# A change to a kernel

A Trainium2 kernel in raw Bass. Each change is traced through the code before it is run; then its result is given, and at the end why.

## The inputs

From the reference program:

~~~python
kernel_name = 'mk_adaln_ffn_d2_seqx_r4_e2e80c'
~~~

The reference program's inputs, by name, type and shape:

~~~text
x: float32 [32, 64, 1024]
cond_512: float32 [32, 128]
L0_cond_weights: float32 [4, 64, 64, 3]
L0_cond_biases: float32 [4, 64]
L0_cond_mod_w: float32 [4, 64, 128]
L0_cond_mod_b: float32 [4, 64]
L0_ffn_A: float32 [64, 16, 1024]
L0_ffn_B: float32 [64, 1024, 16]
L0_ffn_Wr: float32 [64, 1024]
L1_cond_weights: float32 [4, 64, 64, 3]
L1_cond_biases: float32 [4, 64]
L1_cond_mod_w: float32 [4, 64, 128]
L1_cond_mod_b: float32 [4, 64]
L1_ffn_qweight: int32 [128, 1024]
L1_ffn_scales: float32 [1024, 1]
L1_ffn_zeros: float32 [1024, 1]
L1_ffn_bias: float32 [1024]
~~~

## The kernel

This version passes the check below. Parts that the changes do not touch are left out, as marked.

~~~python
from contextlib import ExitStack
import numpy as np
import concourse.bass as bass
import concourse.mybir as mybir
F32 = mybir.dt.float32
F32R = mybir.dt.float32r
I32 = mybir.dt.int32
ALU = mybir.AluOpType
ACT = mybir.ActivationFunctionType
AX = mybir.AxisListType
class Buffers:
    pass
B, C, D = 32, 64, 1024
STYLE = 128
P = 128
NPAIR = B // 2
H = D // 2
# ... lines 18 to 22 left out
KT = D // P
# ... lines 24 to 30 left out
SLOTS = 3
FIRST, END = NPAIR, 2 * NPAIR
def program(nc, t):
    with ExitStack() as outer:
# ... lines 35 to 53 left out
        x_scratch = nc.dram_tensor("x_after_first", [NPAIR, P, D], F32, kind="Internal").ap()
        S = Buffers()
        S.link = sem("link")
        S.edges_clear = sem("edges_clear")
        S.edges_loaded = sem("edges_loaded")
        S.edges_copied = sem("edges_copied")
        S.ident_ready = sem("ident_ready")
        S.eps_ready = sem("eps_ready")
        S.pool_link = sem("pool_link")
        S.style_loaded, S.taps_loaded, S.cols_loaded = sem("style_loaded"), sem("taps_loaded"), sem("cols_loaded")
        S.w1_loaded, S.f3_loaded, S.w2_loaded = sem("w1_loaded"), sem("f3_loaded"), sem("w2_loaded")
        S.down_loaded, S.up_loaded, S.turn_loaded = sem("down_loaded"), sem("up_loaded"), sem("turn_loaded")
        S.down_blurred, S.up_blurred, S.turn_blurred = sem("down_blurred"), sem("up_blurred"), sem("turn_blurred")
        S.hi = {g: sem(f"hi_{g}") for g in ("w1", "f3", "f2", "turn", "w2", "down")}
        S.lo = {g: sem(f"lo_{g}") for g in ("w1", "f3", "f2", "turn", "w2", "down")}
        S.down_ready = sem("down_ready")
        S.scale2_ready, S.scale3_ready, S.demod_ready = sem("scale2_ready"), sem("scale3_ready"), sem("demod_ready")
        S.a_hi_ready, S.a_lo_ready = sem("a_hi_ready"), sem("a_lo_ready")
        S.style_done = sem("style_done")
        S.style_sq_ready = sem("style_sq_ready")
        S.style_tab_ready = sem("style_tab_ready")
        S.pads_ready = sem("pads_ready")
        S.data_pads, S.differences = sem("data_pads"), sem("differences")
        S.middle_done, S.middle_scaled = sem("middle_done"), sem("middle_scaled")
        S.blank_ready = sem("blank_ready")
        S.tiles_cleared = sem("tiles_cleared")
        S.wide_down = sem("wide_down")
        S.sides_cleared = sem("sides_cleared")
        S.down_wide = sem("down_wide")
        S.three_ready = sem("three_ready")
        S.head_blurred = {g: sem(f"head_blurred_{g}") for g in ("down", "f2", "turn")}
        S.squares_done = sem("squares_done")
        S.tables_ready = sem("tables_ready")
        S.inner_done = sem("inner_done")
        S.inner_ready = sem("inner_ready")
        S.root_ready = sem("root_ready")
        S.bias4_ready = sem("bias4_ready")
        S.edge_ready = sem("edge_ready")
        S.edge_done = sem("edge_done")
        S.edges_done = sem("edges_done")
        S.fold3_done = sem("fold3_done")
        S.fold_in_hi = sem("fold_in_hi")
        S.fold_in_ready = sem("fold_in_ready")
        S.fold3_ready = sem("fold3_ready")
        S.fold2_done = sem("fold2_done")
        S.fold3_hi = sem("fold3_hi")
        S.fold2_ready = sem("fold2_ready")
        S.fold2_lo = sem("fold2_lo")
        S.cond_done = sem("cond_done")
        S.cond_out = sem("cond_out")
        S.fold2_hi = sem("fold2_hi")
        S.xin_loaded0 = sem("xin_loaded0")
        S.xin_loaded1 = sem("xin_loaded1")
        S.layer1_done = sem("layer1_done")
        S.xin_hi = sem("xin_hi")
        S.xin_split = sem("xin_split")
        S.cond_ready = sem("cond_ready")
        S.layer1_scaled = sem("layer1_scaled")
        S.layer1_hi = sem("layer1_hi")
        S.layer1_ready = sem("layer1_ready")
        S.turned = sem("turned")
        S.xt_hi = sem("xt_hi")
        S.xt_ready = sem("xt_ready")
        S.x1_ready = sem("x1_ready")
        S.hidden_done = sem("hidden_done")
        S.gated = sem("gated")
        S.gated_turned = sem("gated_turned")
        S.hgt_ready = sem("hgt_ready")
        S.out_done = sem("out_done")
        S.top_max = sem("top_max")
        S.exp_ready = sem("exp_ready")
        S.hgt_hi = sem("hgt_hi")
        S.tail = sem("tail")
        S.res_loaded = sem("res_loaded")
        S.slot_loaded = [sem(f"slot_loaded{k}") for k in range(SLOTS)]
        S.rowsum_read = sem("rowsum_read")
        S.zeros_added = sem("zeros_added")
        S.biased = sem("biased")
        S.y_ready = sem("y_ready")
        S.x1_stored = sem("x1_stored")
        S.quant_loaded = sem("quant_loaded")
        S.consts_loaded = sem("consts_loaded")
        S.ident_clear = sem("ident_clear")
        S.ones_ready = sem("ones_ready")
        S.y_stored = sem("y_stored")
        S.last_stored = sem("last_stored")
        S.quant_ready = sem("quant_ready")
        S.nibble_ready = sem("nibble_ready")
        S.b_hi_ready = sem("b_hi_ready")
        S.b_lo_ready = sem("b_lo_ready")
        S.a_loaded = [sem(f"a_loaded{k}") for k in range(KT)]
        S.b_loaded = [sem(f"b_loaded{k}") for k in range(KT)]
# ... lines 146 to 210 left out
        def edge_loads(sp, s, samples):
            src = x_scratch.rearrange("p (two c) (f j) -> c (p two) f j", two=2, f=2)[:, samples, :, :]
            with nc.allow_non_contiguous_dma(reason="a few words of each row"):
                sp.dma_start(s.x_edge[0:C, 0, samples, 0:4], src[:, :, 0, 0:4]).then_inc(S.edges_loaded, 16)
                sp.dma_start(s.x_edge[C:P, 0, samples, 1:4], src[:, :, 1, 0:3]).then_inc(S.edges_loaded, 16)
                sp.dma_start(s.x_edge[0:C, 1, samples, 0:3], src[:, :, 0, H - 3:H]).then_inc(S.edges_loaded, 16)
                sp.dma_start(s.x_edge[C:P, 1, samples, 0:4], src[:, :, 1, H - 4:H]).then_inc(S.edges_loaded, 16)
        EDGES_LOADED = (16, 16 + 4 * 16)
        def edge_copies(v, s, bufs):
            v.wait_ge(S.x1_ready, 2 * NPAIR + 1)
            v.wait_ge(S.edges_clear, 1)
            for two in range(2):
                n = B - 2 + two
                rows = bufs.res[two * C:(two + 1) * C, :].rearrange("c (f j) -> c f j", f=2)
# ... lines 225 to 276 left out
        def act_root(act, L, s):
# ... lines 278 to 280 left out
            nc.scalar.activation(s.root[:, :], tables_ps[L][:, 256:256 + LAYERS * B], ACT.Sqrt, bias=eps_col[:, 0:1],
# ... lines 282 to 352 left out
        def plain_edge_vector(v, L, s, step):
            V = nc.vector
            lo_half, hi_half = slice(0, C), slice(C, P)
            def wide(tab, like, rows=slice(0, P)):
                return tab[rows, :].unsqueeze(1).broadcast_to([rows.stop - rows.start, like, B])
# ... lines 358 to 372 left out
            if step == 1:
# ... lines 374 to 376 left out
                for side, rows, src, dst in ((0, lo_half, slice(0, 3), slice(0, 3)), (0, hi_half, slice(0, 2), slice(1, 3)),
                                             (1, lo_half, slice(1, 3), slice(0, 2)), (1, hi_half, slice(0, 3), slice(0, 3))):
                    last = V.tensor_tensor(s.edge[1][rows, side, dst, :], s.scaled[rows, side, src, :], wide(bias1, src.stop - src.start, rows), ALU.add)
                last.then_inc(S.edge_ready, 1)
            if step == 2:
# ... lines 382 to 385 left out
                for m, side, rows, src, dst in ((0, 0, lo_half, slice(0, 2), slice(0, 3, 2)), (0, 0, hi_half, slice(0, 1), slice(2, 3)),
                                                (0, 1, lo_half, slice(1, 2), slice(1, 2)), (0, 1, hi_half, slice(0, 2), slice(1, 4, 2)),
                                                (1, 0, slice(0, P), slice(0, 2), slice(1, 4, 2)), (1, 1, slice(0, P), slice(0, 2), slice(0, 3, 2))):
                    last = V.tensor_tensor(s.edge[2][rows, side, dst, :], s.turned[rows, m, side, src, :], wide(s.bias2, len(range(4)[src]), rows), ALU.add)
                link(v, last)
                V.tensor_tensor(s.edge[2][lo_half, 0, 0, :], s.edge[2][lo_half, 0, 0, :], s.edge2[lo_half, :], ALU.add)
                V.tensor_tensor(s.edge[2][hi_half, 1, 3, :], s.edge[2][hi_half, 1, 3, :], s.edge2[hi_half, :], ALU.add).then_inc(S.edge_ready, 1)
            if step == 3:
                v.wait_ge(S.edge_done, 4 * L + 3)
                link(v, V.scalar_tensor_tensor(out=six(s.scaled), in0=blocks(prod_ps[0], 6), scalar=SCALE, in1=wide(scale3, 6), op0=ALU.mult, op1=ALU.mult))
                V.tensor_tensor(six(s.edge[1]), six(s.scaled), wide(s.bias3, 6), ALU.add).then_inc(S.edge_ready, 1)
            if step == 4:
                v.wait_ge(S.edge_done, 4 * L + 4)
                link(v, V.tensor_tensor(cond_edge[:, :, :], blocks(prod_ps[1], 2), wide(demod_tab[:, 3, :], 2), ALU.mult))
                V.tensor_scalar(cond_edge[:, :, :], cond_edge[:, :, :], bias_of(s, 3), None, ALU.add).then_inc(S.edges_done, 1)
# ... lines 401 to 416 left out
        def blur_down(pool, L, s):
# ... lines 418 to 421 left out
            G.tensor_tensor(s.down[:, 1:4:2, :], s.down_three[:, 0:4:3, :], s.down_raw[:, 1:3, :], ALU.add)
            pool_link(pool, G.tensor_tensor(s.down_sum[:, :, :], s.down_three[:, 1:3, :], s.down_raw[:, 0:4:3, :], ALU.add))
            G.tensor_tensor(s.down[:, 2, :], s.down_sum[:, 0, :], s.down_sum[:, 1, :], ALU.add).then_inc(S.down_blurred, 1)
        def blur_up(pool, L, s):
# ... lines 426 to 428 left out
            G.tensor_tensor(s.up_sum[:, 0, :], s.up[:, 3, :], s.up[:, 1, :], ALU.add)
            pool_link(pool, G.tensor_tensor(s.up_sum[:, 1, :], s.up[:, 2, :], s.up[:, 4, :], ALU.add))
            pool_link(pool, G.tensor_scalar(s.up_sum[:, :, :], s.up_sum[:, :, :], 3.0, None, ALU.mult))
            G.tensor_tensor(s.up[:, 2:4, :], s.up_sum[:, :, :], s.up[:, 2:4, :], ALU.add).then_inc(S.up_blurred, 1)
        def blur_turn(pool, L, s):
# ... lines 434 to 437 left out
            G.tensor_tensor(s.turn_out[:, :, :], z(0), z(3), ALU.add)
            pool_link(pool, G.tensor_tensor(s.turn_in[:, :, :], z(1), z(2), ALU.add))
            pool_link(pool, G.tensor_scalar(s.turn_in[:, :, :], s.turn_in[:, :, :], 3.0, None, ALU.mult))
            for tile, (first, second) in enumerate(TURN_TILES):
                two = slice(first, second + 1, second - first) if second > first else slice(first, second - 1 if second else None, second - first)
                last = G.tensor_tensor(s.turn[:, 2 * tile:2 * tile + 2, :], s.turn_in[:, two, :], s.turn_out[:, two, :], ALU.add)
            last.then_inc(S.turn_blurred, 1)
        def sums_vector(v, L, s):
            V = nc.vector
            v.wait_ge(S.taps_loaded, 16 * (L + 1))
            if L:
                link(v, V.tensor_reduce(s.wsum_T[C:P, 2:4, 0, :], s.taps[C:P, :, :, :], AX.X, ALU.add))
            link(v, V.tensor_tensor(s.squares[:, :, :, :], s.taps[:, :, :, :], s.taps[:, :, :, :], ALU.mult))
            link(v, V.tensor_reduce(s.wsum_T[:, 0:2, 0, :], s.squares[:, :, :, :], AX.X, ALU.add))
# ... lines 452 to 454 left out
        def tap_sums_vector(v, s):
            V = nc.vector
            link(v, V.tensor_reduce(s.wsum_T[C:P, 2:4, 0, :], s.taps[C:P, :, :, :], AX.X, ALU.add))
            V.tensor_copy(s.wsum_T[C:P, 2:4, 1, :], s.wsum_T[C:P, 2:4, 0, :])
        def style_vector(v, L, s):
# ... lines 460 to 462 left out
            for l in range(LAYERS):
                last = V.tensor_scalar(style_tab[:, l, :], tables_ps[L][:, 64 + l * B:64 + (l + 1) * B], mod_b(s, l), None, ALU.add)
# ... lines 465 to 475 left out
        def demod_vector(v, L, s, layers):
# ... lines 477 to 480 left out
            V.tensor_scalar(var, tables_ps[L][:, 256 + cols.start:256 + cols.stop], SCALE * SCALE, EPS, ALU.mult, ALU.add)
# ... lines 482 to 484 left out
            link(v, V.tensor_scalar(newton, newton, -0.5, 1.5, ALU.mult, ALU.add))
# ... lines 486 to 508 left out
        def inner_vector(v, L, s, step):
            V = nc.vector
            v.wait_ge(S.inner_done, 2 * L + step + 1)
            if step == 0:
                link(v, V.tensor_tensor(s.inner[:, :], inner_ps[L][:, 0:B], scale3[:, :], ALU.mult))
                V.scalar_tensor_tensor(out=s.inner[:, :], in0=s.inner[:, :], scalar=SCALE, in1=s.bias3[:, :], op0=ALU.mult, op1=ALU.add).then_inc(S.inner_ready, 1)
            else:
                link(v, V.scalar_tensor_tensor(out=bias4[:, :], in0=inner_ps[L][:, B:2 * B], scalar=SCALE, in1=demod_tab[:, 3, :], op0=ALU.mult, op1=ALU.mult))
                V.tensor_scalar(bias4[:, :], bias4[:, :], bias_of(s, 3), None, ALU.add).then_inc(S.bias4_ready, 1)
        def at(tab, c, a, bufs):
            n = 2 * c + a - bufs.first_sample
            return tab[:, n:n + 1] if isinstance(n, int) else tab[:, bass.ds(n, 1)]
# ... lines 521 to 551 left out
        def act_fold_start(act, c, bufs, first=False):
# ... lines 553 to 555 left out
            if not first or bufs.first_sample:
                act.wait_ge(S.fold3_done, c)
                act.nop(nofuse=True)
# ... lines 559 to 580 left out
        def act_fold3(act, c, bufs, first=False):
# ... lines 582 to 586 left out
            act.nop(nofuse=True)
# ... lines 588 to 636 left out
        def act_split(act, c, a, bufs, first=False):
# ... lines 638 to 642 left out
            act.nop(nofuse=True)
            nc.scalar.activation(bufs.x_hi[a][:, :], x_in[a][:, :], ACT.Identity, scale=at(style_tab[:, 0, :], c, a, bufs)).then_inc(S.xin_hi, 1)
        def dve_split(v, c, a, bufs, first=False):
# ... lines 646 to 648 left out
            src = x_in[a][:, :]
            sc = at(style_tab[:, 0, :], c, a, bufs)
            v.wait_ge(S.xin_hi, 2 * c + a + 1)
            nc.vector.scalar_tensor_tensor(out=bufs.x_lo[a][:, :], in0=src, scalar=sc, in1=bufs.x_hi[a][:, :].bitcast(F32),
# ... lines 653 to 661 left out
        def act_layer1(act, c, a, bufs):
            act.wait_ge(S.layer1_done, 2 * c + a + 1)
            act.nop(nofuse=True)
            ps, hi = conv_ps[a], bufs.h_hi[a]
            nc.scalar.activation(ps[:, :], ps[:, :], ACT.Identity, bias=at(bias1, c, a, bufs), scale=at(scale1, c, a, bufs)).then_inc(S.layer1_scaled, 1)
# ... lines 667 to 680 left out
        def act_cond(act, c, a, bufs):
            act.wait_ge(S.cond_done, 2 * c + a + 1)
            act.nop(nofuse=True)
            nc.scalar.activation(bufs.cond[:, a, 1:H - 1], conv_ps[a][:, 1:H - 1], ACT.Identity, bias=at(bias4, c, a, bufs),
# ... lines 685 to 692 left out
        def act_layer1_parity(act, c, a, bufs):
            act.wait_ge(S.layer1_done, 2 * c + a + 1)
            act.nop(nofuse=True)
            data = bufs.data[a]
            for rows, parity, first in ((slice(0, C), 1, EVEN + 1), (slice(0, C), 0, ODD), (slice(C, P), 0, EVEN + 1), (slice(C, P), 1, ODD + 1)):
                last = nc.scalar.activation(data[rows, first:first + HALF], conv_ps[a][rows, parity:H:2], ACT.Identity,
                                            bias=at(bias1, c, a, bufs)[rows], scale=at(scale1, c, a, bufs)[rows])
# ... lines 700 to 717 left out
        def act_fold2_whole(act, c, bufs):
            act.wait_ge(S.fold2_done, c + 1)
            act.nop(nofuse=True)
# ... lines 721 to 729 left out
        def dve_filter_sums(v, c, bufs):
# ... lines 731 to 733 left out
            nc.vector.tensor_tensor(flat(whole[:, E_PAIRS:E_PAIRS + 2, :, :]), flat(whole[:, 0:E_PAIRS:2, :, :]), flat(whole[:, 1:E_PAIRS:2, :, :]),
                                    ALU.add).then_inc(S.fold2_lo, 1)
        def act_filters(act, c, bufs):
            act.wait_ge(S.fold2_hi, 2 * c + 1)
            act.wait_ge(S.cond_done, 2 * c)
            act.nop(nofuse=True)
# ... lines 740 to 761 left out
        def act_middle(act, c, a, bufs):
            act.wait_ge(S.middle_done, 2 * c + a + 1 - bufs.plain_samples)
            act.nop(nofuse=True)
            nc.scalar.activation(bufs.data[a][:, 0:HALF], fold_ps[a][:, 0:HALF], ACT.Identity, bias=at(bias4, c, a, bufs),
                                 scale=at(demod_tab[:, LAYERS - 1, :], c, a, bufs)).then_inc(S.middle_scaled, 1)
        def dve_join(v, c, a, bufs):
            v.wait_ge(S.cond_done, 2 * c + a + 1)
            v.wait_ge(S.middle_scaled, 2 * c + a + 1)
            v.nop(nofuse=True)
            nc.vector.scalar_tensor_tensor(out=bufs.cond[:, a, :].rearrange("p (t two) -> p two t", two=2), in0=conv_ps[a][:, :].rearrange("p (two t) -> p two t", two=2),
                                           scalar=at(demod_tab[:, LAYERS - 1, :], c, a, bufs), in1=bufs.data[a][:, 0:HALF].unsqueeze(1).broadcast_to([P, 2, HALF]),
                                           op0=ALU.mult, op1=ALU.add).then_inc(S.cond_out, 1)
        def act_ends(act, c, a, bufs):
            n = 2 * c + a - bufs.first_sample
            ends = cond_edge[:, :, n:n + 1] if isinstance(n, int) else cond_edge[:, :, bass.ds(n, 1)]
# ... lines 777 to 854 left out
            last.then_inc(S.out_done, 1)
        def pe_adapter_out(pe, f, bufs, n):
            pe.wait_ge(S.hgt_ready, 2 * f + 2)
            cols = slice(n * 512, (n + 1) * 512)
            for k in range(KT):
                nc.tensor.matmul(prod_ps[n][:, :], bufs.xt_hi[:, k, :], bufs.b_hi[:, k, cols], start=(k == 0), stop=False)
                nc.tensor.matmul(prod_ps[n][:, :], bufs.xt_hi[:, k, :], bufs.b_lo[:, k, cols], start=False, stop=False)
                last = nc.tensor.matmul(prod_ps[n][:, :], bufs.xt_lo[:, k, :], bufs.b_hi[:, k, cols], start=False, stop=(k == KT - 1))
            last.then_inc(S.out_done, 1)
        def act_exp(act, f, bufs):
            act.wait_ge(S.top_max, f + 1)
            nc.scalar.activation(bufs.gate_exp[:, :], bufs.scores[:, :], ACT.Exp, bias=bufs.neg_max[:, 0:1]).then_inc(S.exp_ready, 1)
        def act_gated_turn(act, f, bufs):
            for n in range(2):
                act.wait_ge(S.gated_turned, 2 * f + n + 1)
                nc.scalar.activation(bufs.xt_hi[:, 4 * n:4 * n + 4, :], turn_ps[n][:, :].rearrange("p (k o) -> p k o", k=4),
                                     ACT.Identity).then_inc(S.hgt_hi, 1)
        TOP_STEPS = 9
        def dve_route(v, f, bufs):
            V = nc.vector
            n = [0]
            def step(ins):
                n[0] += 1
                ins.then_inc(S.tail, 1)
                v.wait_ge(S.tail, TOP_STEPS * f + n[0])
                v.nop(nofuse=True)
            v.wait_ge(S.hidden_done, 3 * f + 1)
            step(V.tensor_copy(bufs.scores[:, :], hidden_ps[0][:, 0:NE]))
            step(V.max(bufs.top[:, 0:8], bufs.scores[:, :]))
            V.tensor_scalar(bufs.neg_max[:, :], bufs.top[:, 0:1], -1.0, None, ALU.mult).then_inc(S.top_max, 1)
            step(V.match_replace(bufs.rest[:, :], bufs.top[:, 0:8], bufs.scores[:, :], LOWEST))
            step(V.max(bufs.top[:, 8:16], bufs.rest[:, :]))
            step(V.match_replace(bufs.rest2[:, :], bufs.top[:, 8:16], bufs.rest[:, :], LOWEST))
            step(V.tensor_tensor(bufs.chosen[:, :], bufs.rest2[:, :], bufs.scores[:, :], ALU.is_lt))
            v.wait_ge(S.exp_ready, f + 1)
            step(V.tensor_tensor(bufs.gate[:, :], bufs.gate_exp[:, :], bufs.chosen[:, :], ALU.mult))
            step(V.tensor_reduce(bufs.norm[:, 0:1], bufs.gate[:, :], AX.X, ALU.add))
            step(V.reciprocal(bufs.norm[:, 1:2], bufs.norm[:, 0:1]))
            V.tensor_scalar(bufs.norm[:, 2:3], bufs.norm[:, 1:2], LORA_SCALE, None, ALU.mult)
        def dve_gate(v, f, n, bufs):
            v.wait_ge(S.hidden_done, 3 * f + n + 1)
            by_rank = lambda ap: ap.rearrange("p (r k) -> p r k", k=NE)
            first, end = max(GROUPS[n][0], NE), GROUPS[n][1]
            shift = GROUPS[n][0]
            nc.vector.tensor_tensor(by_rank(bufs.gated[:, first - NE:end - NE]), by_rank(hidden_ps[n][:, first - shift:end - shift]),
                                    bufs.gate[:, :].unsqueeze(1).broadcast_to([P, (end - first) // NE, NE]), ALU.mult).then_inc(S.gated, 1)
        def dve_gated_turn(v, f, bufs):
            for n in range(2):
                v.wait_ge(S.hgt_hi, 2 * f + n + 1)
                low(bufs.xt_lo[:, 4 * n:4 * n + 4, :], turn_ps[n][:, :].rearrange("p (k o) -> p k o", k=4),
                    bufs.xt_hi[:, 4 * n:4 * n + 4, :]).then_inc(S.hgt_ready, 1)
        def dve_first_residual(v, f, bufs):
            v.wait_ge(S.res_loaded, 16 * (f + 1))
            for n in range(2):
                cols = slice(n * 512, (n + 1) * 512)
                v.wait_ge(S.out_done, 2 * f + n + 1)
                nc.vector.scalar_tensor_tensor(out=bufs.res[:, cols], in0=prod_ps[n][:, :], scalar=bufs.norm[:, 2:3], in1=bufs.res[:, cols],
                                               op0=ALU.mult, op1=ALU.add).then_inc(S.x1_ready, 1)
        def evicted(f, n=0):
            return 2 * NPAIR + 3 * (f - NPAIR) + n + 1
        def pe_quant(pe, f, n, bufs, apart=False):
            if n == 0:
                pe.wait_ge(S.xt_ready, 2 * f + 2)
            if n == 0 or apart:
                pe.wait_ge(S.x1_ready, evicted(f - 1, n + 1) if apart else evicted(f))
            cols = slice(n * QCOLS, (n + 1) * QCOLS)
            out = (conv_ps[0] if apart and n == 2 else hidden_ps[n])[:, 0:QCOLS]
            for k in range(KT):
                nc.tensor.matmul(out, bufs.xt_hi[:, k, :], bufs.quant[:, k, cols], start=(k == 0), stop=False)
                last = nc.tensor.matmul(out, bufs.xt_lo[:, k, :], bufs.quant[:, k, cols], start=False, stop=(k == KT - 1))
            last.then_inc(S.out_done, 1)
        def dve_second_residual(v, f, bufs, apart=False, last=False, parts=(0, 1, 2), whole=True):
# ... lines 927 to 933 stand in the diff
                cols = thirds[n]
                ps = conv_ps[0] if apart and n == 2 else hidden_ps[n]
                if n:
                    v.wait_ge(S.out_done, evicted(f, n))
                nc.vector.tensor_tensor(bufs.scaled[:, cols], ps[:, QCOLS - (cols.stop - cols.start):QCOLS], bufs.scales[:, cols], ALU.mult).then_inc(S.x1_ready, 1)
                if n == 0:
                    v.wait_ge(S.rowsum_read, g + 2)
                    nc.vector.scalar_tensor_tensor(out=bufs.res[:, :], in0=bufs.zeros[:, :], scalar=bufs.neg_sum[:, 0:1], in1=bufs.res[:, :],
                                                   op0=ALU.mult, op1=ALU.add).then_inc(S.zeros_added, 1)
                    if last:
                        v.wait_ge(S.zeros_added, g + 1)
                if last:
                    v.wait_ge(S.x1_ready, evicted(f, n + 1))
                    nc.vector.tensor_tensor(bufs.res[:, cols], bufs.res[:, cols], bufs.scaled[:, cols], ALU.add).then_inc(S.y_ready, 1)
            if not last and whole:
                v.wait_ge(S.zeros_added, g + 1)
                v.wait_ge(S.x1_ready, evicted(f, 3))
                nc.vector.tensor_tensor(bufs.res[:, :], bufs.res[:, :], bufs.scaled[:, :], ALU.add).then_inc(S.y_ready, 1)
        set0, set1 = Buffers(), Buffers()
        conv = Buffers()
        conv_buffers(conv)
        level0 = ExitStack()
        buf0 = level_buffers(conv, 0)
        T0 = lambda n, s, d=F32: tensor(level0, n, s, d)
        buf0.a_hi = T0("a_hi", [P, KT, NE + KR], F32R)
        with ExitStack() as stage:
            a_raw = tensor(stage, "a_raw", [P, KT, NE + KR], F32)
        buf0.a_lo = T0("a_lo", [P, KT, NE + KR], F32R)
        buf0.scores, buf0.rest, buf0.rest2 = T0("scores", [P, NE]), T0("rest", [P, NE]), T0("rest2", [P, NE])
        buf0.chosen = buf0.rest
        buf0.gate_exp, buf0.gate, buf0.top = T0("gate_exp", [P, NE]), T0("gate", [P, NE]), T0("top", [P, 2 * 8])
        buf0.neg_max, buf0.norm = T0("neg_max", [P, 1]), T0("norm", [P, 3])
        buf0.cond = T0("cond0", [P, 2, H])
        late = ExitStack()
        setup_kept(late, 0, set0)
        setup_edges(late, 0, set0)
        late.close()
        buf0.b_hi = T0("b_hi", [P, KT, D], F32R)
        with ExitStack() as stage:
            setup_inputs(stage, 0, set0)
            setup_down(stage, 0, set0)
            setup_up(stage, 0, set0)
            setup_turn(stage, 0, set0)
        with ExitStack() as stage:
            b_raw = tensor(stage, "b_raw", [P, KT, D], F32)
        buf0.b_lo = T0("b_lo", [P, KT, D], F32R)
        buf0.xt, buf0.res = T0("xt0", [P, KT, 2, P], F32R), T0("res0", [P, D])
        buf0.xt_hi, buf0.xt_lo = buf0.xt[:, :, 0, :], buf0.xt[:, :, 1, :]
        with ExitStack() as stage:
            R = lambda n, s: tensor(stage, n, s, F32R)
            buf0.sum_hi, buf0.sum_lo = R("sum_hi", [P, 2, 2, P]), R("sum_lo", [P, 2, 2, P])
            buf0.right_hi, buf0.right_lo = [R(f"right_hi{a}", [P, SPAN]) for a in range(2)], [R(f"right_lo{a}", [P, SPAN]) for a in range(2)]
        setup_inputs(level0, 1, set1)
        setup_kept(level0, 1, set1)
        blank = buf0.res[:, 0:P]
        buf0.gated = buf0.cond[:, :, :].rearrange("p a h -> p (a h)")
        level0.close()
        level1 = ExitStack()
        T1 = lambda n, s, d=F32: tensor(level1, n, s, d)
        buf1 = [level_buffers(conv, 1) for _ in range(SLOTS)]
        for n in (1, 2):
            buf1[n].cond = T1(f"cond1{n}", [P, 2, H])
        setup_edges(level1, 1, set1)
        packed = T1("packed", [P, D], I32)
        with ExitStack() as stage:
            setup_turn(stage, 1, set1)
# ... lines 1000 to 1008 stand in the diff
            b.xt_hi, b.xt_lo = T1(f"xt_hi1{n}", [P, KT, P], F32R), T1(f"xt_lo1{n}", [P, KT, P], F32R)
        data1, whole1 = [T1(f"data1{a}", [P, DATA]) for a in range(2)], T1("whole1", [P, E_PAIRS + 2, 2, P])
        for b in buf1:
            b.data, b.whole = data1, whole1
            b.sum_hi, b.sum_lo, b.right_hi, b.right_lo = buf0.sum_hi, buf0.sum_lo, buf0.right_hi, buf0.right_lo
        level1.close()
        def act_chunks(act, first, end, loaded, raw, hi, ready):
            for k in range(first, end):
                act.wait_ge(loaded[k], 16)
                nc.scalar.activation(hi[:, k, :], raw[:, k, :], ACT.Identity).then_inc(ready, 1)
        def act_a(act, first, end):
            act_chunks(act, first, end, S.a_loaded, a_raw, buf0.a_hi, S.a_hi_ready)
        def act_b(act, first, end):
            act_chunks(act, first, end, S.b_loaded, b_raw, buf0.b_hi, S.b_hi_ready)
        def dve_a(v, first, end):
            for k in range(first, end):
                v.wait_ge(S.a_hi_ready, k + 1)
                low(buf0.a_lo[:, k, :], a_raw[:, k, :], buf0.a_hi[:, k, :]).then_inc(S.a_lo_ready, 1)
        def dve_b(v, first, end):
            for k in range(first, end):
                v.wait_ge(S.b_hi_ready, k + 1)
                low(buf0.b_lo[:, k, :], b_raw[:, k, :], buf0.b_hi[:, k, :]).then_inc(S.b_lo_ready, 1)
        def dve_nibbles(v, first, end):
            for k in range(first, end):
                if k >= 2:
                    v.wait_ge(S.quant_ready, k - 1)
                nc.vector.tensor_scalar(nibble[k % 2][:, :], packed[:, :], 4 * k, 15, ALU.logical_shift_right, ALU.bitwise_and).then_inc(S.nibble_ready, 1)
        def act_nibbles(act, first, end):
            for k in range(first, end):
                act.wait_ge(S.nibble_ready, k + 1)
                nc.scalar.activation(quant[:, k, ONES:], nibble[k % 2][:, :], ACT.Identity).then_inc(S.quant_ready, 1)
        def sp_sample(sp, pair, a):
            rows = pair[a * C:(a + 1) * C, :]
            done = (S.xin_loaded0, S.xin_loaded1)[a]
            sp.dma_start(x_in[a][0:C, 0:H], rows[:, 0:H]).then_inc(done, 16)
            sp.dma_start(x_in[a][C:P, 1:H + 1], rows[:, H:D]).then_inc(done, 16)
        def sp_load(sp, c, first):
            for a in range(2):
                sp_sample(sp, x_pairs[c] if first else x_scratch[c - NPAIR], a)
        block = outer.enter_context(nc.Block())
        @block.sync
        def _(sp):
            sp.dma_start(set0.head[:, :], t["L0_head"]).then_inc(S.style_loaded, 16)
            sp.dma_start(set0.taps[:, :, :, :], t["L0_taps"]).then_inc(S.taps_loaded, 16)
            sp.dma_start(set0.cols[:, :], t["L0_cols"]).then_inc(S.cols_loaded, 16)
            sp.dma_start(set0.down_raw[:, :, :], t["L0_down"]).then_inc(S.down_loaded, 16)
            sp.dma_start(set0.x_edge[:, :, :, :], t["x_edge"]).then_inc(S.edges_loaded, 16)
            sp.dma_start(set0.w1_raw[:, :], t["L0_w1"]).then_inc(S.w1_loaded, 16)
            sp_sample(sp, x_pairs[0], 0)
            sp.dma_start(set0.f3_raw[:, :], t["L0_f3"]).then_inc(S.f3_loaded, 16)
            sp.dma_start(set0.up[:, 1:5, :], t["L0_up"]).then_inc(S.up_loaded, 16)
            sp_sample(sp, x_pairs[0], 1)
            edge_weight_loads(sp, 0, set0)
            for k in range(KT):
                sp.dma_start(a_raw[:, k, :], t["adapter_in"][:, k, :]).then_inc(S.a_loaded[k], 16)
            sp.wait_ge(S.xin_split, 2)
            sp_load(sp, 1, True)
            sp.wait_ge(S.style_done, 1)
            sp.wait_ge(S.demod_ready, 1)
            sp.wait_ge(S.turn_blurred, 1)
            sp.wait_ge(S.edge_done, 1)
            for group in FOLD_GROUPS:
                sp.wait_ge(S.lo[group], 1)
            for k in range(KT):
                sp.dma_start(b_raw[:, k, :], t["adapter_out"][:, k, :]).then_inc(S.b_loaded[k], 16)
            with sp.Fori(1, NPAIR - 1) as i:
                sp.wait_ge(S.xin_split, 2 * i + 2)
                sp_load(sp, i + 1, True)
            sp.wait_ge(S.cond_done, 2 * (NPAIR - 1))
            first_loads(sp, 1, set1)
            sp.dma_start(set1.f3_raw[:, :], t["L1_f3"]).then_inc(S.f3_loaded, 16)
            sp.dma_start(set1.cols[:, :], t["L1_cols"]).then_inc(S.cols_loaded, 16)
            sp.wait_ge(S.xin_split, 2 * NPAIR)
            sp.wait_ge(S.x1_stored, 16)
            sp_load(sp, NPAIR, False)
            sp.wait_ge(S.fold2_done, NPAIR)
            sp.dma_start(set1.down_raw[:, :, :], t["L1_down"]).then_inc(S.down_loaded, 16)
            sp.dma_start(set1.up[:, 1:5, :], t["L1_up"]).then_inc(S.up_loaded, 16)
            sp.wait_ge(S.xin_split, 2 * NPAIR + 2)
            sp_load(sp, NPAIR + 1, False)
            sp.wait_ge(S.hidden_done, 3 * NPAIR)
            sp.dma_start(set1.turn_raw[:, 3:8, :], t["L1_turn"]).then_inc(S.turn_loaded, 16)
            sp.dma_start(packed[:, :], t["L1_ffn_qweight"]).then_inc(S.quant_loaded, 16)
            sp.dma_start(set1.w2_raw[:, :], t["L1_w2"]).then_inc(S.w2_loaded, 16)
            sp.wait_ge(S.edges_clear, 1)
            sp.wait_ge(S.x1_stored, 16 * (NPAIR - 1))
            edge_loads(sp, set1, slice(0, B - 2))
            sp.wait_ge(S.xin_split, 2 * NPAIR + 4)
# ... lines 1097 to 1103 stand in the diff
                sp_load(sp, i + 1, False)
            for n in range(3):
                cols = slice(max(n * QCOLS, ONES) - ONES, (n + 1) * QCOLS - ONES)
                sp.wait_ge(S.y_ready, NPAIR + n)
                sp.dma_start(out_pairs[NPAIR - 1][:, cols], buf1[(END - 1) % SLOTS].res[:, cols]).then_inc(S.last_stored, 16)
            sp.wait_ge(S.last_stored, 48)
        @block.gpsimd
        def _(pool):
            nc.gpsimd.memset(eps_col[:, :], EPS).then_inc(S.eps_ready, 1)
            nc.gpsimd.memset(ident[:, :], 0.0).then_inc(S.ident_clear, 1)
            pool.wait_ge(S.ident_clear, 1)
            nc.gpsimd.affine_select(out=ident[:, :], in_=ident[:, :], compare_op=ALU.not_equal, fill=1.0, base=0,
                                    pattern=[[-1, P]], channel_multiplier=1).then_inc(S.ident_ready, 1)
            pool.wait_ge(S.ident_ready, 1)
            nc.gpsimd.tensor_scalar(set0.three[:, :], ident[:, :], 3.0, None, ALU.mult).then_inc(S.three_ready, 1)
            for w in (fold2_hi, fold2_lo):
                clear = nc.gpsimd.memset(w[:, :].rearrange("p (q c) -> p q c", c=C)[:, 0:6:5, :].bitcast(F32), 0.0)
            clear.then_inc(S.tiles_cleared, 1)
            pool.wait_ge(S.cond_done, 1)
            pool.dma_start(buf0.res[:, :], x_pairs[0]).then_inc(S.res_loaded, 16)
            def next_residual(i):
                pool.wait_ge(S.x1_ready, 2 * i + 3)
                pool.dma_start(x_scratch[i], buf0.res[:, :]).then_inc(S.x1_stored, 16)
                pool.wait_ge(S.x1_stored, 16 * i + 16)
                pool.dma_start(buf0.res[:, :], x_pairs[i + 1]).then_inc(S.res_loaded, 16)
            with pool.Fori(0, NPAIR - 2) as i:
                next_residual(i)
            pool.wait_ge(S.fold2_done, NPAIR)
            fold_pads(pool, set1)
            blur_down(pool, 1, set1)
            blur_up(pool, 1, set1)
            blurred_lo(pool, 1, set1, "f2")
            next_residual(NPAIR - 2)
            pool.wait_ge(S.hidden_done, 3 * NPAIR)
            nc.gpsimd.memset(set1.x_edge[:, :, :, :], 0.0).then_inc(S.edges_clear, 1)
            turn_pads(pool, set1)
            blur_turn(pool, 1, set1)
            pool.wait_ge(S.x1_ready, 2 * NPAIR + 1)
            pool.dma_start(x_scratch[NPAIR - 1], buf0.res[:, :]).then_inc(S.x1_stored, 16)
            pool.wait_ge(S.x1_stored, 16 * NPAIR)
# ... lines 1144 to 1174 stand in the diff
            pool.wait_ge(S.y_stored, 16 * (NPAIR - 1))
        @block.tensor
        def _(pe):
            pe.wait_ge(S.blank_ready, 1)
            for _ in range(3):
                nc.tensor.matmul(conv_ps[1][:, 0:2 * P], blank, blank.unsqueeze(1).broadcast_to([P, 2, P]), start=True, stop=True)
            style_tensor(pe, 0, set0)
            head_blur(pe, set0, "down")
            squares_tensor(pe, 0, set0)
            plain_edge_tensor(pe, 0, set0, 0)
            head_blur(pe, set0, "f2")
            pe_layer1(pe, 0, 0, buf0, True)
            pe_fold3(pe, 0, buf0, True)
            head_blur(pe, set0, "turn")
            pe_fold2(pe, 0, buf0, True)
            plain_edge_tensor(pe, 0, set0, 1)
            inner_tensor(pe, 0, set0, 0)
            pe_layer1(pe, 0, 1, buf0, True)
            pe_cond(pe, 0, 0, buf0)
            inner_tensor(pe, 0, set0, 1)
            plain_edge_tensor(pe, 0, set0, 2)
            pe_cond(pe, 0, 1, buf0)
            plain_edge_tensor(pe, 0, set0, 3)
            pe.wait_ge(S.ident_ready, 1)
            def first_step(i, first, conv=buf0):
                c = i + 1
                second = conv is not buf0
                pe_layer1(pe, c, 0, conv, second)
                if first:
                    pe_turn(pe, i, buf0, False)
                    pe_layer1(pe, c, 1, conv)
                    pe_fold3(pe, c, conv)
                    pe_hidden_hi(pe, i, 0, 6, buf0)
                    pe_fold2(pe, c, conv)
                    pe_hidden_hi(pe, i, 6, KT, buf0)
                    for n in range(3):
                        pe_hidden_lo(pe, i, n, buf0)
                else:
                    pe_turn(pe, i, buf0, False)
                    pe_layer1(pe, c, 1, conv)
                    pe_fold3(pe, c, conv, second)
                    pe_hidden(pe, i, 0, buf0)
                    pe_fold2(pe, c, conv, second)
            def first_products(i, first=False, conv=buf0):
                c = i + 1
                pe_cond(pe, c, 0, conv)
                pe_gated_turn(pe, i, buf0)
                pe_cond(pe, c, 1, conv)
            def first_pair(i, first):
                first_step(i, first)
                if not first:
                    for n in (1, 2):
                        pe_hidden(pe, i, n, buf0)
                first_products(i)
                if first:
                    for n in range(2):
                        pe_adapter_out_hi(pe, i, buf0, n)
                    for n in range(2):
                        pe_adapter_out_lo(pe, i, buf0, n)
                else:
                    for n in range(2):
                        pe_adapter_out(pe, i, buf0, n)
            def middle_pair(i):
                c = i + 1
                pe_layer1(pe, c, 0, buf0)
                pe_turn(pe, i, buf0, False)
                pe_layer1(pe, c, 1, buf0)
                pe.wait_ge(S.middle_scaled, 2 * c)
                pe_fold3(pe, c, buf0)
                pe_hidden(pe, i, 0, buf0)
                pe_fold2(pe, c, buf0)
                for n in (1, 2):
# ... lines 1247 to 1265 left out
            slot = lambda f: buf1[f % SLOTS]
# ... lines 1267 to 1329 left out
            loops = (END - FIRST - 1 - AHEAD) // SLOTS
            with pe.Fori(0, loops - 1) as n:
                for j in range(SLOTS):
                    second_step(SLOTS * n + (FIRST + 1 + j), buf1[(FIRST + 1 + j) % SLOTS])
            for j in range(SLOTS):
                f = FIRST + 1 + SLOTS * (loops - 1) + j
                second_step(f, slot(f), SLOTS - 1 - j, slot(f + 1) if j == SLOTS - 1 else None)
            f = END - AHEAD
            pe.wait_ge(S.cond_out, 2 * END - 1)
# ... lines 1339 to 1349 left out
        def _(act):
# ... lines 1351 to 1457 left out
            split(NPAIR, buf1[NPAIR % SLOTS], True)
# ... lines 1459 to 1463 left out
            slot = lambda f: buf1[f % SLOTS]
# ... lines 1465 to 1543 left out
            loops = (END - FIRST - 1 - AHEAD) // SLOTS
            with act.Fori(0, loops - 1) as n:
                for j in range(SLOTS):
                    second_step(SLOTS * n + (FIRST + 1 + j), buf1[(FIRST + 1 + j) % SLOTS])
            for j in range(SLOTS):
                f = FIRST + 1 + SLOTS * (loops - 1) + j
                second_step(f, slot(f), SLOTS - 1 - j)
            for f in range(END - AHEAD + 1, END):
                act_turn(act, f, slot(f))
        @block.vector
        def _(v):
# ... lines 1555 to 1659 left out
            v.wait_ge(S.cond_done, 2 * (NPAIR - 1))
            for a in range(2):
                for w in (conv.h_hi[a], conv.h_lo[a]):
                    nc.vector.memset(w[0:C, 0:1].bitcast(F32), 0.0)
                    nc.vector.memset(w[0:C, H + 1:H + 2].bitcast(F32), 0.0)
                    nc.vector.memset(w[C:P, 0:2].bitcast(F32), 0.0)
            slot = lambda f: buf1[f % SLOTS]
            f, c = NPAIR - 2, NPAIR - 1
            dve_fold_start(v, c, buf0)
            first_step(f)
            sums_vector(v, 1, set1)
            first_gates(f)
            for n in (1, 2):
                dve_gate(v, f, n, buf0)
            style_vector(v, 1, set1)
            raw_lo(v, 1, set1, "w1")
            raw_lo(v, 1, set1, "f3")
            dve_gated_turn(v, f, buf0)
            split(NPAIR, slot(NPAIR), True)
            scale2_vector(v)
            fold_tables(v, 1, set1)
            layer1_tables(v, 1, set1)
            bias_vector(v, 1, set1)
            dve_fold_start(v, NPAIR, slot(NPAIR))
            dve_first_residual(v, f, buf0)
            f, c = NPAIR - 1, NPAIR
            first_step(f, conv=slot(c))
            first_gates(f, conv=slot(c))
            inner_vector(v, 1, set1, 0)
            dve_fold_start(v, c + 1, slot(c + 1))
            for n in (1, 2):
                dve_gate(v, f, n, buf0)
            inner_vector(v, 1, set1, 1)
            dve_gated_turn(v, f, buf0)
            c = NPAIR + 1
            split(c, slot(c))
            dve_fold3(v, c, slot(c))
            v.wait_ge(S.quant_loaded, 16)
            v.wait_ge(S.turn_blurred, 2)
            nc.vector.memset(quant[:, :, 0:ONES].bitcast(F32), 1.0).then_inc(S.ones_ready, 1)
            dve_nibbles(v, 0, 4)
            v.wait_ge(S.res_loaded, 16 * NPAIR)
            dve_fold2(v, c, slot(c))
            dve_fold_start(v, c + 1, slot(c + 1))
            dve_nibbles(v, 4, 5)
            dve_layer1(v, c, 0, slot(c))
            dve_nibbles(v, 5, 6)
            dve_first_residual(v, f, buf0)
            nc.vector.memset(whole1[C:P, E_PAIRS - 1, :, C:P], 0.0)
            for a in range(2):
                dve_data_pads(v, c, a, slot(c))
            edge_copies(v, set1, buf0)
            dve_layer1(v, c, 1, slot(c))
            nc.vector.memset(set1.edge[1][C:P, 0, 0, :], 0.0)
            nc.vector.memset(set1.edge[1][0:C, 1, 2, :], 0.0)
            nc.vector.memset(set1.edge[2][:, :, :, :], 0.0)
            plain_edge_vector(v, 1, set1, 0)
            c = NPAIR + 2
            dve_fold3(v, c, slot(c))
            split(c, slot(c))
            plain_edge_vector(v, 1, set1, 1)
            dve_fold_start(v, c + 1, slot(c + 1))
            dve_fold2(v, c, slot(c))
            for a in range(2):
                dve_layer1(v, c, a, slot(c))
            c = NPAIR + AHEAD
            dve_fold3(v, c, slot(c))
            split(c, slot(c))
            dve_nibbles(v, 6, KT)
            plain_edge_vector(v, 1, set1, 2)
            dve_fold2(v, c, slot(c))
            plain_edge_vector(v, 1, set1, 3)
# ... lines 1732 to 1738 stand in the diff
            split(c + 1, slot(c + 1))
            dve_fold3(v, c + 1, slot(c + 1))
            dve_second_residual(v, f, slot(f))
            dve_filter_sums(v, c + 1, slot(c + 1))
            dve_fold_start(v, c + 2, slot(c + 2))
            def second_step(i, bufs, left=AHEAD):
                c = i + AHEAD
                dve_turn(v, i, bufs)
                dve_filters(v, c, bufs)
                dve_differences(v, c, 0, bufs)
                if left:
                    dve_fold3(v, c + 1, bufs)
                dve_differences(v, c, 1, bufs)
                for a in range(2):
                    dve_parity_lo(v, c, a, bufs)
                dve_second_residual(v, i, bufs, parts=(0, 1), whole=False)
                if left:
                    dve_filter_sums(v, c + 1, bufs)
                    split(c + 1, bufs)
                dve_second_residual(v, i, bufs, parts=(2,), whole=False)
                dve_join(v, c, 0, bufs)
                if not left:
                    dve_turn(v, i + 1, slot(i + 1))
                else:
                    dve_second_residual(v, i, bufs, parts=())
                dve_join(v, c, 1, bufs)
                if not left:
                    dve_second_residual(v, i, bufs, parts=())
                if left > 1:
                    dve_fold_start(v, c + 2, bufs)
            loops = (END - FIRST - 1 - AHEAD) // SLOTS
            with v.Fori(0, loops - 1) as n:
                for j in range(SLOTS):
                    second_step(SLOTS * n + (FIRST + 1 + j), buf1[(FIRST + 1 + j) % SLOTS])
            for j in range(SLOTS):
                f = FIRST + 1 + SLOTS * (loops - 1) + j
                second_step(f, slot(f), SLOTS - 1 - j)
            f = END - AHEAD
            dve_turn(v, f + 1, slot(f + 1))
            dve_second_residual(v, f, slot(f), True)
            dve_turn(v, f + 2, slot(f + 2))
            dve_second_residual(v, f + 1, slot(f + 1), True)
            dve_second_residual(v, f + 2, slot(f + 2), True, last=True)
def polyphase(a):
    return np.concatenate([a[..., 0::2], a[..., 1::2]], axis=-1)
def shifted(w, offsets):
    return np.stack([w[:, :, k] if 0 <= k < TAPS else np.zeros_like(w[:, :, 0]) for k in offsets])
def level_arrays(cond, w, biases, mod_w, mod_b):
    halves = lambda make: np.concatenate([make(0), make(1)], axis=0)
    twice = lambda m: np.concatenate([m, m], axis=-1)
    head = np.concatenate([cond.T] + [twice(mod_w[l].T) for l in range(LAYERS)], axis=1)
    cols = np.concatenate([twice(mod_b).T, twice(biases).T], axis=1)
    by_in = lambda l, offsets: shifted(w[l], offsets).transpose(2, 0, 1)
    by_out = lambda l, offsets: shifted(w[l], offsets).transpose(1, 0, 2)
    flat = lambda a: a.reshape(P, -1)
    same = lambda l: flat(halves(lambda j: by_in(l, [1 + 2 * q - f - j for q in range(2) for f in range(2)])))
    return {
        "head": head, "cols": cols, "taps": w.reshape(2, 2, C, C, TAPS).transpose(0, 3, 1, 2, 4).reshape(P, 2, C, TAPS),
        "w1": same(0), "w2": same(2),
        "f3": flat(halves(lambda g: by_out(2, [2 * n + f - g for n in range(2) for f in range(2)]))),
        "up": halves(lambda j: by_in(1, [m - 3 + j for m in (2, 4, 3, 5)])),
        "down": halves(lambda j: by_in(3, [m - 3 + j for m in (5, 4, 3, 2)])),
        "turn": halves(lambda g: by_out(1, [m - 2 + 2 * g for m in range(5)])),
    }
def lay_out(inputs):
    a = {k: np.asarray(v) for k, v in inputs.items()}
    x = polyphase(a["x"])
    out = {"x": x.reshape(NPAIR, P, D)}
    even, odd, pad = x[:, :, 0:H], x[:, :, H:D], np.zeros_like(x[:, :, 0:1])
    sides = lambda first, last: np.stack([np.concatenate(first, axis=2), np.concatenate(last, axis=2)], axis=1).transpose(2, 1, 0, 3)
    out["x_edge"] = np.concatenate([sides([even[:, :, 0:4]], [even[:, :, H - 3:H], pad]),
                                    sides([pad, odd[:, :, 0:3]], [odd[:, :, H - 4:H]])], axis=0)
# ... lines 1811 to 1814 left out
    out["adapter_in"] = np.concatenate([rows(a["L0_ffn_Wr"]), rows(a["L0_ffn_A"].transpose(1, 0, 2).reshape(KR, D))], axis=2)
    b = polyphase(a["L0_ffn_B"].transpose(0, 2, 1))
    out["adapter_out"] = b.reshape(NE, KT, 2, D).transpose(2, 0, 1, 3).reshape(P, KT, D)
    out["L1_ffn_qweight"] = polyphase(a["L1_ffn_qweight"])
    for n in ("scales", "zeros", "bias"):
        out[f"L1_ffn_{n}"] = polyphase(a[f"L1_ffn_{n}"].reshape(1, D))
    return out
def kernel(**inputs):
# ... lines 1823 to 1830 left out
    tensors["out"] = nc.dram_tensor("out_x", (NPAIR, P, D), F32, kind="ExternalOutput").ap()
# ... lines 1832 to 1834 left out
    return np.ascontiguousarray(y.transpose(0, 1, 3, 2)).reshape(B, C, D)
~~~

## The check

Each version is built for the chip and then run in the instruction-level simulator with its race detector on. The run must end, and the outputs must be finite and agree with the reference within bounds. A version can fail by a data race, a semaphore race, a deadlock, NaN or inf, wrong values, a read of memory that it has not written, or a refusal by the build. The simulator fills memory that was never written with NaN and refuses most reads of bytes that still belong to an earlier tile. The race detector takes semaphore waits and drains, with what follows from them, as order. Queue order serves between TensorE's matmuls and transposes, except in the row-tile case below; on another engine it does not order a compute instruction's write after an earlier compute instruction's read, whatever the distance. It also counts as data races, when nothing orders them, two engines on one PSUM bank and 32-partition quadrant, reads included; two matmuls from different row tiles of one tiling mode into one bank and quadrant; and two Pool instructions in which different Q7 cores both read or both write the same 16 partitions, the cores being counted from each operand's start partition. A wait on an engine's compute instruction covers its earlier compute instructions. Most reads of SBUF or PSUM bytes last written under another tensor's name are refused, padding included.

## Change 1, to the kernel above

~~~diff
--- before.py
+++ after.py
@@ -927,7 +927,7 @@
             g = f - NPAIR
             thirds = [slice(max(n * QCOLS, ONES) - ONES, (n + 1) * QCOLS - ONES) for n in range(3)]
             if 0 in parts:
-                v.wait_ge(S.biased, g + 1)
+                v.wait_ge(S.biased, 16 * (g + 1))
                 v.wait_ge(S.out_done, evicted(f))
                 nc.vector.tensor_scalar(bufs.neg_sum[:, :], hidden_ps[0][:, 0:1], -1.0, None, ALU.mult).then_inc(S.rowsum_read, 1)
             for n in parts:
@@ -1000,9 +1000,9 @@
         nibble = [T1(f"nibble{i}", [P, D], I32) for i in range(2)]
         quant = T1("quant", [P, KT, ONES + D], F32R)
         buf1[0].cond = T1("cond10", [P, 2, H])
-        scales, zeros, bias = T1("scales", [P, D]), T1("zeros", [P, D]), T1("bias", [P, D])
+        scales, zeros = T1("scales", [P, D]), T1("zeros", [P, D])
         for n, b in enumerate(buf1):
-            b.quant, b.scales, b.zeros, b.bias = quant, scales, zeros, bias
+            b.quant, b.scales, b.zeros = quant, scales, zeros
             b.scaled = T1(f"scaled{n}", [P, D])
             b.neg_sum = T1(f"neg_sum{n}", [P, 1])
             b.res = T1(f"res1{n}", [P, D])
@@ -1097,7 +1097,7 @@
             sp_load(sp, NPAIR + 2, False)
             sp.wait_ge(S.x1_stored, 16 * NPAIR)
             sp.wait_ge(S.edges_copied, 1)
-            for dst, src in ((scales, t["L1_ffn_scales"]), (zeros, t["L1_ffn_zeros"]), (bias, t["L1_ffn_bias"])):
+            for dst, src in ((scales, t["L1_ffn_scales"]), (zeros, t["L1_ffn_zeros"])):
                 sp.dma_start(dst[:, :], src.broadcast_to([P, D])).then_inc(S.consts_loaded, 16)
             with sp.Fori(NPAIR + 2, END - 1) as i:
                 sp.wait_ge(S.xin_split, 2 * i + 2)
@@ -1144,31 +1144,31 @@
             pool.wait_ge(S.edges_copied, 1)
             def load_residual(f, slot):
                 pool.dma_start(buf1[slot].res[:, :], x_scratch[f - NPAIR]).then_inc(S.slot_loaded[slot], 16)
-            def add_bias(slot, loads):
-                b = buf1[slot]
+            def add_bias(f, slot, loads):
+                if not isinstance(f, int) or f > FIRST:
+                    pool.wait_ge(S.biased, 16 * (f - FIRST))
                 pool.wait_ge(S.slot_loaded[slot], 16 * loads)
-                nc.gpsimd.tensor_tensor(b.res[:, :], b.res[:, :], b.bias[:, :], ALU.add).then_inc(S.biased, 1)
+                pool.nop(nofuse=True)
+                pool.dma_start(buf1[slot].res[:, :], t["L1_ffn_bias"].broadcast_to([P, D]), accum_op=ALU.add).then_inc(S.biased, 16)
             def store_output(f, slot):
                 pool.wait_ge(S.y_ready, f - NPAIR + 1)
                 pool.dma_start(out_pairs[f - NPAIR], buf1[slot].res[:, :]).then_inc(S.y_stored, 16)
             for f in range(FIRST, FIRST + SLOTS):
                 load_residual(f, f % SLOTS)
-            pool.wait_ge(S.consts_loaded, 16 * 3)
+            pool.wait_ge(S.consts_loaded, 16 * 2)
             pool.wait_ge(S.edges_done, 2)
-            for n in range(2):
-                add_bias((FIRST + n) % SLOTS, 1)
+            add_bias(FIRST, FIRST % SLOTS, 1)
             with pool.Fori(0, (END - FIRST - 1 - AHEAD) // SLOTS) as n:
                 for j in range(SLOTS):
                     f = SLOTS * n + (FIRST + j)
                     slot = (FIRST + j) % SLOTS
+                    add_bias(f + 1, (slot + 1) % SLOTS, n + (1 if j + 1 < SLOTS else 2))
                     store_output(f, slot)
-                    add_bias((slot + 2) % SLOTS, n + (1 if j + 2 < SLOTS else 2))
                     pool.wait_ge(S.y_stored, 16 * (f - NPAIR) + 16)
                     load_residual(f + SLOTS, slot)
             for f in range(END - 1 - AHEAD, END - 1):
+                add_bias(f + 1, (f + 1) % SLOTS, (f + 1 - FIRST) // SLOTS + 1)
                 store_output(f, f % SLOTS)
-                if f + 2 < END:
-                    add_bias((f + 2) % SLOTS, (f + 2 - FIRST) // SLOTS + 1)
                 if f + SLOTS < END:
                     pool.wait_ge(S.y_stored, 16 * (f - NPAIR) + 16)
                     load_residual(f + SLOTS, f % SLOTS)
@@ -1732,7 +1732,7 @@
             dve_layer1(v, c, 0, slot(c))
             plain_edge_vector(v, 1, set1, 4)
             dve_layer1(v, c, 1, slot(c))
-            v.wait_ge(S.consts_loaded, 16 * 3)
+            v.wait_ge(S.consts_loaded, 16 * 2)
             f = FIRST
             dve_turn(v, f, slot(f))
             dve_fold_start(v, c + 1, slot(c + 1))
~~~

### Trace

1. Inventory, in diff order.
 - `dve_second_residual`: the wait on `S.biased` goes from `g + 1` to `16 * (g + 1)`.
 - Level-1 allocation: `bias` [P, D] F32 (4096 bytes per partition) and `b.bias` go. `scaled`, `neg_sum`, `res1*`, `xt_*1*`, `data1*` and `whole1` are allocated later.
 - SP: two constant loads instead of three on `S.consts_loaded`.
 - Pool: `add_bias` becomes a wait on `S.biased`, a wait on `slot_loaded`, a nop and an accumulating DMA from DRAM `L1_ffn_bias` into `res`. It adds 16 to `S.biased`.
 - Pool prologue: `consts_loaded` wait 48 to 32, and one bias instead of two.
 - Pool loop and tail: the bias of `f + 1` now precedes the store of `f`, where the bias of `f + 2` used to follow it.
 - Vector: `consts_loaded` wait 48 to 32.

2. Legality of the new DMA. It is issued by `pool.dma_start(..., accum_op=ALU.add)`. The Trainium skill's DMA page ties accumulation during a DMA to SWDGE, which is the GpSimd queue, so the issuer is right. Both sides are F32, so there is no cast. The destination `buf1[slot].res[:, :]` is a full [128, 1024] SBUF tile that names each element once. The source is `t["L1_ffn_bias"].broadcast_to([P, D])`, the same form the SP loop used for this tensor. It repeats rows on the source side only, which that page allows. Each run is 4 KiB and contiguous, so descriptors are few. Closed.

3. Trip counts. `AHEAD` is set in a left-out line. The vector code runs `c = NPAIR + 2` and then `c = NPAIR + AHEAD`, and ends with f, f+1 and f+2 from `END - AHEAD`, so it is 3. `(32 - 16 - 1 - 3) // 3` is 4 trips. The Pool loop covers f = 16..27 and the tail is `range(28, 31)`, f = 28, 29, 30. Biases are issued for 16 in the prologue, 17..28 in the loop and 29, 30, 31 in the tail. That makes 16 biases, each frame once.

4. Load counts in `add_bias`. `FIRST % 3` is 1.
 - n=0, j=0: frame 17, slot 2, loads 1. This is the prologue load.
 - n=0, j=1: frame 18, slot 0, loads 1.
 - n=0, j=2: frame 19, slot `(0 + 1) % 3` = 1, loads 2. The second load of slot 1 is `load_residual(19, 1)`, issued at j=0 of the same trip. It is available.
 - n=2, j=1: frame 24, slot 0, loads 3. Slot 0 has held 18, 21 and 24. Right.
 - n=3, j=2: frame 28, slot 1, loads 5 (16, 19, 22, 25, 28). Right.
 - Tail: frame 29 gives `13 // 3 + 1` = 5 (17, 20, 23, 26, 29), frame 30 gives 5, and frame 31 gives 6 on slot 1. Load 31 is issued at f=28, since 31 < 32. All counts match.

5. Can two biases in flight mix their increments on one semaphore? The skill warns that two DMAs in flight sharing a semaphore can satisfy a wait for the first. Here `pool.wait_ge(S.biased, 16 * (f - FIRST))` precedes each bias: frame 17 waits for 16, frame 24 for 128, frame 31 for 240. All earlier biases have therefore landed in full, and only one is in flight. The vector wait `16 * (g + 1)` for g=0 is 16 and for g=15 is 256, each reached only by the last increment of its own bias. The guard `not isinstance(f, int) or f > FIRST` skips only frame 16, where the threshold would be 0. No semaphore race.

6. Is the accumulate ordered with the other accesses of `res`?
 - Load before accumulate: `pool.wait_ge(S.slot_loaded[slot], 16 * loads)` demands the full count and stands on the issuing engine.
 - Accumulate before Vector: `v.wait_ge(S.biased, 16 * (g + 1))` stands under `if 0 in parts`. Each frame's first call includes part 0, both in `parts=(0, 1)` and in the default. The `scalar_tensor_tensor` with `zeros`, the final add and the `last=True` thirds come later on the same engine.
 - Vector before store: `S.y_ready` at `f - NPAIR + 1`, unchanged.
 - Store before the next load: `S.y_stored` at `16 * (f - NPAIR) + 16`, unchanged.
 - The bias of f+1 may run beside the Vector work and store of f, but these use different slots. No race is found.

7. Does placing bias f+1 ahead of store f close a cycle? In trip f=16, bias 17 waits for `biased` 16 and slot 2's prologue load. Neither depends on y(16). For frame 19 at f=18, the load was issued at f=16 after y(16) was stored. Vector on frame f needs bias f, which Pool issued in trip f-1 after waiting only for y(f-2) and older. So bias 31, at f=30, needs `biased` 240 and load 31, which needs y_stored for frame 28. SP's final `y_ready` waits need Vector frame 31, which needs 256 on `biased`. Every dependence points to an earlier frame, so no cycle.

8. `consts_loaded`. The SP loop increments it twice, for a total of 32. Both printed waiters ask for `16 * 2`. Vector reads `scales` and `zeros` after 32, which requires both loads. The new DMA reads the external DRAM input, so it needs no constant load. A leftover wait for 48 would hang, but none is printed. Likewise, no printed line outside the removed code reads `b.bias`.

9. The allocation shift. Tensors after `zeros` drop by 4 KiB and may now lie on other level-0 bytes. Which are written early? `whole1` is memset on Vector, and pads go into `data1`, after `dve_first_residual(v, f, buf0)` for f=15 but before `edge_copies` reads `buf0.res` and with no wait on Pool's store of it. Could `whole1` now slide onto `res0`? Level 0 places `a_hi`, `a_lo`, `b_hi`, `b_lo` and `xt0` below `res0`, and the shared `sum_*`/`right_*` buffers just above it. A `whole1` formerly above `res0` would have sat in the range of those buffers and set1's. One formerly below it moves onto `xt0` or `b_lo`, whose last matmuls are covered by the `out_done` waits. NE, DATA, `tensor` and `setup_edges` are left out, so exact addresses cannot be formed. The printed order points to the harmless case without proving it.

10. Other shifted tensors. `res1*` loads start after `x1_stored` 16 * NPAIR and `edges_copied`, when `buf0.res` is no longer read. `scaled`, `neg_sum` and `xt_*1*` are first written in the second pass. The level-1 space total falls.

11. Did the removed Pool instruction order anything else? It only wrote `res` and raised `biased`, and the DMA now does both. The waits on `edges_done` and `slot_loaded` remain. The added `pool.nop(nofuse=True)` stands between the wait and the DMA and alters no memory. The symbolic thresholds have the form already built for `y_stored`.

12. Values. `res + bias` in fp32 is formed once per frame before the zeros term, the same sum as before. The tail has two stores in flight on `y_stored` (29 and 30), but the only later wait is the full total, `16 * (NPAIR - 1)`.

13. Weighing. Counts, slots and thresholds agree from the first to the last trip. The riskiest new access is the accumulate's read and write of `res`, closed by the `slot_loaded` wait before it and the `16 * (g + 1)` wait after it. What stays open is the 4 KiB shift against unprinted addresses. The forecast is a pass.

Verdict before the run: it passes the check (chance of passing: 84 in 100).

### Result

The version passed the check.

## Why change 1 passed

A near version failed with a semaphore race:

~~~text
SemaphoreRace: DVE (I-5068) waits for semaphore $202 biased >= 16, which can be met by Pool (I-306) (incremented it to 16) and also by Pool (I-317) (incremented it to 32): on hardware the wait may pass after either.
~~~

From that version to this one:

~~~diff
--- before.py
+++ after.py
@@ -1145,8 +1145,10 @@
             def load_residual(f, slot):
                 pool.dma_start(buf1[slot].res[:, :], x_scratch[f - NPAIR]).then_inc(S.slot_loaded[slot], 16)
-            def add_bias(slot, loads):
-                b = buf1[slot]
+            def add_bias(f, slot, loads):
+                if not isinstance(f, int) or f > FIRST:
+                    pool.wait_ge(S.biased, 16 * (f - FIRST))
                 pool.wait_ge(S.slot_loaded[slot], 16 * loads)
-                pool.dma_start(b.res[:, :], t["L1_ffn_bias"].broadcast_to([P, D]), accum_op=ALU.add).then_inc(S.biased, 16)
+                pool.nop(nofuse=True)
+                pool.dma_start(buf1[slot].res[:, :], t["L1_ffn_bias"].broadcast_to([P, D]), accum_op=ALU.add).then_inc(S.biased, 16)
             def store_output(f, slot):
                 pool.wait_ge(S.y_ready, f - NPAIR + 1)
@@ -1156,15 +1158,15 @@
             pool.wait_ge(S.consts_loaded, 16 * 2)
             pool.wait_ge(S.edges_done, 2)
-            add_bias(FIRST % SLOTS, 1)
+            add_bias(FIRST, FIRST % SLOTS, 1)
             with pool.Fori(0, (END - FIRST - 1 - AHEAD) // SLOTS) as n:
                 for j in range(SLOTS):
                     f = SLOTS * n + (FIRST + j)
                     slot = (FIRST + j) % SLOTS
-                    add_bias((slot + 1) % SLOTS, n + (1 if j + 1 < SLOTS else 2))
+                    add_bias(f + 1, (slot + 1) % SLOTS, n + (1 if j + 1 < SLOTS else 2))
                     store_output(f, slot)
                     pool.wait_ge(S.y_stored, 16 * (f - NPAIR) + 16)
                     load_residual(f + SLOTS, slot)
             for f in range(END - 1 - AHEAD, END - 1):
-                add_bias((f + 1) % SLOTS, (f + 1 - FIRST) // SLOTS + 1)
+                add_bias(f + 1, (f + 1) % SLOTS, (f + 1 - FIRST) // SLOTS + 1)
                 store_output(f, f % SLOTS)
                 if f + SLOTS < END:
~~~

The risky place is the one semaphore `S.biased`, which now counts accumulating DMAs. Vector starts frame `g` on `v.wait_ge(S.biased, 16 * (g + 1))`, so that value must mean that exactly this frame's bias has landed.

In the near version, `add_bias` issued the DMA after only the `slot_loaded` wait. Frame 16's bias and frame 17's bias could then both be in flight. The message shows `biased >= 16` being met by Pool I-306 or by I-317; these are likely the biases of frames 16 and 17.

The DMA page of the Trainium skill gives the rule: increments of two DMAs in flight on one semaphore mix, so a threshold can pass before the first has landed. Vector could then read `res` half biased, and the accumulate could overwrite its update. That chip effect was not run.

Here `pool.wait_ge(S.biased, 16 * (f - FIRST))` stands before every bias after the first: 16 for frame 17, 240 for frame 31. One bias is in flight at a time, so each Vector threshold, 16 to 256, has a single producer. The wait closes no cycle, since it needs only the previous bias. Before the change, `S.biased` counted Pool compute instructions by 1, so no DMA completions could mix.

The trace in hindsight. The forecast was right. Step 5 decided it: it named the shared semaphore, quoted the wait that serialises the biases and gave thresholds 16, 128 and 240, which recount correctly. Steps 3, 4 and 7 also recount: 4 trips, 16 biases, six loads of slot 1 by frame 31, and no cycle.

Step 3 inferred `AHEAD` from printed calls. Step 9 rested on left-out allocation lines and a guess about where `whole1` lands; the pass settles that doubt for the simulator only.

To carry over. When a compute instruction that raises a shared semaphore is replaced by a DMA, check that each DMA's issue is ordered after the full count of the previous one on that semaphore or after the waits that this count is to meet, or that each one in flight has its own, or that the waits take the full total of those in flight.
